# Differential cross-attention followed by a ternary-weight feed-forward layer

A Trainium2 kernel in raw Bass, and a series of changes to it. Each change is traced through the code, then its result is given.

Setup transposes the weights and the context through PSUM, stores split keys and values in `k_store` and `v_store`, and turns the two feed-forward weights into ternary tiles. The main part then runs 16 blocks of 512 rows, in which PE forms scores, attention sums and projections in the eight banks of `ps`, act takes exponentials and high halves, dve and pool take low halves and norms, and sp moves data. `STEPS` interleaves the eight query groups of a block with queries of the next block; groups 2k and 2k+1 are the two maps of one differential pair, combined by `normalise`. Order between engines comes from hand-written semaphore counts, which the blocks scale by the block index through `wait`.

## The inputs

The reference program's inputs, by name, type and shape:

~~~text
x: float32 [4, 2048, 512]
ctx_1024: float32 [4, 154, 512]
L0_xattn_Wq: float32 [1024, 512]
L0_xattn_Wk: float32 [512, 512]
L0_xattn_Wv: float32 [256, 512]
L0_xattn_Wo: float32 [512, 512]
L0_xattn_lam: float32 []
L0_xattn_g: float32 [512]
L0_ffn_ln1_g: float32 [512]
L0_ffn_ln1_b: float32 [512]
L0_ffn_w1: float32 [2048, 512]
L0_ffn_b1: float32 [2048]
L0_ffn_ln2_g: float32 [2048]
L0_ffn_ln2_b: float32 [2048]
L0_ffn_w2: float32 [512, 2048]
L0_ffn_b2: float32 [512]
~~~

## The kernel

This version passes the check below. Parts that the changes do not touch are left out, as marked.

~~~python
import math
from contextlib import ExitStack
import concourse.bass as bass
from concourse import mybir
F32 = mybir.dt.float32
F16 = mybir.dt.float16
ALU = mybir.AluOpType
ACT = mybir.ActivationFunctionType
AX = mybir.AxisListType
P = 128
D = 512
KD = D // P
BATCH, T, S = 4, 2048, 154
H, KV, DH = 16, 8, 32
HID = 2048
JH = HID // P
TB = 512
TT = TB // P
NBLK = BATCH * T // TB
BLK_PER_BATCH = T // TB
UNITS = 2 * H
KUNITS = 2 * KV
QM = UNITS * DH // P
UPT = P // DH
SR = S - P
SPAD = P + DH
STK = 3 * DH
STKM = STK + 2
MSCALE = 64.0
WSCALE = 256.0
ASCALE = 16.0
PSCALE = 1024.0
VSCALE = 16.0
OSCALE = PSCALE * VSCALE
EPS = 1e-5
LAMBDA_INIT = 0.8 - 0.6 * math.exp(-0.3 * 12)
UPB = 3
TBLK = -(-UNITS // UPB)
NT = TT * TBLK
TSTEP = 4
ORDER = [m for p in range(QM // 2) for m in (p, p + QM // 2)]
STEPS = [(w[0], int(w[1])) for w in (
    "q0 q1 s0 q2 s1 v0 s2 v1 s3 v2 s4 a0 v3 q3 l0 s5 v4 q4 l1 s6 a1 v5 q5 s7 v6 a2 v7 a3").split()]
WFIRST = 13
PROLOGUE = [(w.rstrip("0123456789"), int(w.lstrip("tqmrxys") or 0)) for w in (
    " ".join(f"t{n}" for n in range(18)) + " xs t18 t19 xr t20 t21 xt t22 t23 q0 t24 t25 q1 t26 t27 q2 t28 t29 "
    "q3 t30 t31 q4 ys r0 m0 yr q5 m1 q6 q7 yt m2 m3").split()]
MSHARE = [range(0, 8), range(8, 20), range(20, 32), range(32, NT)]
QLATE = 6
WCHUNK = 4
TFIRST = 1
TLAST = TFIRST + -(-NT // TSTEP) - 1
PAIR = 2 * UPT
QDMA = 3 * UPT * 16
def key_unit(slot):
    u = UPT * ORDER[slot // UPT] + slot % UPT
    return u // H * KV + (u % H) // (H // KV)
def maxima_beside(j):
    first = TSTEP * (j - TFIRST)
    return list(range(max(first, 0), max(min(first + TSTEP, NT), 0)))
def wait(eng, sem, c, per, k):
    if isinstance(c, int) and c * per + k <= 0:
        return
    eng.wait_ge(sem, c * per + k)
def build(nc, x, ctx, wq, wk, wv, wo, lam, g, ln1_g, ln1_b, w1, b1, ln2_g, ln2_b, w2, b2, out):
    x_blk = x.rearrange("b t d -> (b t) d").rearrange("(c s p) d -> c p s d", s=TT, p=P)
    out_blk = out.rearrange("b t d -> (b t) d").rearrange("(c s p) d -> c p s d", s=TT, p=P)
    k_store = nc.dram_tensor("k_store", (STKM, KUNITS, BATCH, SPAD), F16, kind="Internal").ap()
    v_store = nc.dram_tensor("v_store", (BATCH, P, KV * DH + QM // 2 * P), F32, kind="Internal").ap()
    VM = KV * DH
    with ExitStack() as es:
        def sb(name, shape, dt):
            return es.enter_context(nc.sbuf_tensor(name, shape, dt))
        def sem(name):
            return es.enter_context(nc.semaphore(name))
        ps = es.enter_context(nc.psum_tensor("ps", [P, 8, 512], F32))
        B_SREST, B_Q, B_O, B_L = 4, 5, 6, 7
        def query_bank(n):
            return B_L if n in (1, QM - 1) else B_Q
        B_H = 4
        wqT_hi, wqT_lo = sb("wqT_hi", [P, KD, 2 * H * DH], F16), sb("wqT_lo", [P, KD, 2 * H * DH], F16)
        woT_hi, woT_lo = sb("woT_hi", [P, KD, D], F16), sb("woT_lo", [P, KD, D], F16)
        w1T, w2T = sb("w1T", [P, KD, HID], F16), sb("w2T", [P, JH, D], F16)
        ident, ident16 = sb("ident", [P, P], F32), sb("ident16", [P, P], F16)
# ... lines 85 to 88 left out
        NV = sum(n for _, n in vec_src)
# ... lines 90 to 107 left out
        NSTG = 5
# ... lines 109 to 113 left out
        def part(words):
            cut[0] += words
            assert cut[0] <= 2 * HID * D // P
            return arena[:, cut[0] - words:cut[0]]
# ... lines 118 to 139 left out
        attn_sq = attn_raw[:, 2 * TB:4 * TB].rearrange("p (b t) -> p b t", b=2)
        o_first, l_first, cross_a, cross_b, l_prod = (attn_raw[:, n * TB:(n + 1) * TB] for n in range(4, 9))
        sq_acc = sb("sq_acc", [P, TB], F32)
        negmaxT = sq_acc[0:2 * UNITS, 0:TB // 2].bitcast(F16)
        signs = attn_raw[:, 0:4 * TB].bitcast(F16).rearrange("p (n e t) -> p n e t", n=4, e=2)
        tern = attn_raw[:, 4 * TB:6 * TB].bitcast(F16).rearrange("p (n t) -> p n t", n=4)
        k16 = attn_raw[:, 0:KV * BATCH * SPAD // 2].bitcast(F16).rearrange(
            "p (m e b s) -> p m e b s", m=KUNITS // UPT, e=2, b=BATCH)
        vec_rows = sq_acc[0:NV, 0:P]
        v_new = attn_raw[:, 6 * TB:].rearrange("p (b n) -> p b n", b=2)
        bias_sums = attn_raw[:, TB:TB + 4 * JH].rearrange("p (e j) -> p e j", e=2)
        ln2_rows = attn_raw[0:4, 0:D]
        pick = sq_acc[0:4, P:3 * P].rearrange("p (e n) -> p e n", e=2)
        krows = k_att[0:2]
# ... lines 154 to 164 left out
        s_vec, s_vect, s_vecc = sem("vectors_loaded"), sem("vectors_transposed"), sem("vectors_copied")
        s_w = [sem(f"ffn_weights_loaded{n}") for n in range(2 * WCHUNK)]
        s_stage = [sem(f"stage_loaded{n}") for n in range(NSTG)]
        s_tile, s_tile_hi, s_tile_out = sem("tile_transposed"), sem("tile_hi"), sem("tile_out")
        s_gcol = sem("g_scaled")
        s_kv, s_k_hi, s_k_lo = sem("kv_product"), sem("k_hi"), sem("k_lo")
        s_kst, s_vst = sem("k_stored"), [sem("v_stored0"), sem("v_stored1")]
        s_krst, s_vnew = sem("key_rows_stored"), sem("v_new")
        s_krows, s_v0 = sem("key_rows"), sem("v_cleared")
        s_aabs = sem("abs_summed_by_scalar")
        s_abs, s_abssum, s_scale = sem("abs_summed"), sem("abs_total"), sem("scale_step")
        s_sign, s_ternT, s_ternC = sem("sign_ready"), sem("ternary_transposed"), sem("ternary_copied")
        s_tern = [sem("even_ternary_ready"), sem("odd_ternary_ready")]
# ... lines 178 to 207 left out
        N_KV_TILES = 2 * BATCH + D // P + VM // P
        KGRP = [(m, pair) for m in range(KUNITS * DH // P) for pair in range(BATCH // 2)]
        NTERN = 2 * JH
        NVEC = len(vec_src) + 2
        T_WQ, T_WO = N_KV_TILES, N_KV_TILES + QM
        TERN_BANK = (4, 6)
        WLAG = 1
        VEC_AT = N_KV_TILES - 3
        def keys_beside(n):
            return [g for g in range(len(KGRP)) if T_WQ + g // 2 == n]
        def sums_beside(n, odd):
            return [g for g in range(odd, 2 * WCHUNK, 2) if T_WQ + WLAG + g == n]
        def values_beside(n):
            return [b for b in range(BATCH) if T_WQ + len(KGRP) // 2 + b == n]
        def ternary_out(copy, n):
            src = ps[:, TERN_BANK[n % 2], 0:TB // 2].bitcast(F16).rearrange("p (k r) -> p k r", k=KD)
            if n < JH:
                return copy(w1T[:, :, n * P:(n + 1) * P], src)
            r, q = divmod(n - JH, KD)
            return copy(w2T[:, KD * q:KD * q + KD, r * P:(r + 1) * P], src)
        def ffn_piece(g):
            return arena[:, g * JH * D // WCHUNK:(g + 1) * JH * D // WCHUNK]
        def natural(n):
            if n < JH:
                return w1n[:, n, :], 0
            r, q = divmod(n - JH, KD)
            return w2n[:, r, q * D:(q + 1) * D], 1
        block = es.enter_context(nc.Block())
        @block.sync
        def _(sp):
            def store_keys(m):
                sp.wait_ge(s_k_lo, 2 * m + 2)
                for c3, e in enumerate((0, 0, 1)):
                    dst = k_store[DH * c3:DH * c3 + DH, UPT * m:UPT * m + UPT, :, :]
                    sp.dma_start(dst.rearrange("d u b s -> u d (b s)"), k16[:, m, e, :, :].rearrange(
                        "p b s -> p (b s)")).then_inc(s_kst, 16)
            def setup():
                for n, (src, rows, _, _) in enumerate(tiles):
                    if n >= NSTG:
                        sp.wait_ge(s_tile, n - NSTG + 1)
                    sp.dma_start(stage[0:rows, n % NSTG, :], src).then_inc(s_stage[n % NSTG], 16)
                    if n == VEC_AT:
                        for at, (src, n_rows) in zip(vec_at, vec_src):
                            sp.dma_start(vec_rows[at:at + n_rows, :], src.rearrange("(k p) -> k p", p=P)).then_inc(s_vec, 16)
                        sp.dma_start(neglam[:], lam.rearrange("(a b) -> a b", a=1).broadcast_to([P, 1])).then_inc(s_vec, 16)
                        sp.dma_start(out_const[:], b2.rearrange("(a d) -> a d", a=1).broadcast_to([P, D])).then_inc(s_vec, 16)
                    c = n - WFIRST
                    if 0 <= c < WCHUNK:
                        sp.dma_start(w1n[:, c * JH // WCHUNK:(c + 1) * JH // WCHUNK, :], w1.rearrange(
                            "(c r p) d -> c p r d", p=P, c=WCHUNK)[c]).then_inc(s_w[c], 16)
                    elif WCHUNK <= c < 2 * WCHUNK:
                        r = c - WCHUNK
                        sp.dma_start(w2n[:, r, :], w2.rearrange("(r p) h -> r p h", p=P)[r]).then_inc(s_w[c], 16)
                    if n == T_WQ:
                        sp.wait_ge(s_krows, 2)
                        for b in range(BATCH):
                            sp.dma_start(k_store[STK:STKM, :, b, :], krows).then_inc(s_krst, 16)
                    if 0 <= n - T_WQ - NSTG < KUNITS // UPT:
                        store_keys(n - T_WQ - NSTG)
                for b in range(BATCH):
                    sp.wait_ge(s_vnew, 9 * b + 9)
                    sp.dma_start(v_store[b], v_new[:, b % 2, :]).then_inc(s_vst[b % 2], 16)
                sp.wait_ge(s_sign, JH)
                load_x_in(0)
                sp.wait_ge(s_krst, 16 * BATCH)
                sp.wait_ge(s_kst, 16 * 3 * KUNITS // UPT)
                for half in range(2):
                    sp.wait_ge(s_vst[half], 16 * BATCH // 2)
                load_k_max(0, 0)
                load_kv_att(0, 0)
                load_x_in(1)
                sp.wait_ge(s_sign, NTERN)
            def batch_of(c):
                return c // BLK_PER_BATCH if isinstance(c, int) else sp.snap(c // BLK_PER_BATCH)
            def load_k_max(c, b):
                wait(sp, s_t, c, NT, 0)
                sp.dma_start(k_max[0:STKM], k_store[:, :, b, :]).then_inc(s_kmax, 16)
            def load_kv_att(c, b):
                wait(sp, s_pv, c, QM, 0)
                sp.dma_start(k_att[0:STKM], k_store[:, :, b, :]).then_inc(s_katt, 16)
                sp.dma_start(v_att[:], v_store[b]).then_inc(s_vatt, 16)
            def load_x_in(c):
                wait(sp, s_xt, c, TT, 0)
                sp.dma_start(x_in, x_blk[c]).then_inc(s_xin, 16)
            def load_x_res(c):
                wait(sp, s_stored, c, 16 * TT, 0)
                sp.dma_start(x_res, x_blk[c]).then_inc(s_xres, 16)
            def stack_queries(c, p, before):
# ... lines 296 to 299 left out
                for i in range(UPT):
                    slots = stack[:, PAIR * p:PAIR * (p + 1), :].rearrange("p (n i) t -> p n i t", n=2)
                    for c3, e in enumerate((0, 1, 0)):
                        sp.dma_start(slots[DH * c3:DH * c3 + DH, :, i, :],
                                     q_pair[p % 2][DH * i:DH * i + DH, :, e, :]).then_inc(s_qst[p % 2], 16)
            def stack_maxima(c):
                wait(sp, s_nmc, c, 1, 1)
                for e in range(2):
                    sp.dma_start(stack[STK + e:STK + e + 1, :, :],
                                 negmaxT[UNITS * e:UNITS * (e + 1), :]).then_inc(s_nmst, 16)
            def store(c):
                for tt in range(TT):
                    wait(sp, s_out, c, TT, tt + 1)
                    sp.dma_start(out_blk[c][:, tt, :], x_res[:, tt, :]).then_inc(s_stored, 16)
# ... lines 314 to 340 left out
        def _(pool):
            def setup():
                pool.memset(ident[:], 0.0).then_inc(s_ident0, 1)
                pool.wait_ge(s_ident0, 1)
                pool.affine_select(out=ident[:], in_=ident[:], compare_op=ALU.not_equal, fill=1.0, base=0,
                                   pattern=[[-1, P]], channel_multiplier=1).then_inc(s_ident, 1)
                pool.memset(neghalf[:], -0.5).then_inc(s_ident, 1)
                pool.wait_ge(s_ident, 2)
            def power(slot, ready, done, c, parts=1):
                for n in range(parts):
                    cols = slice(n * TT // parts, (n + 1) * TT // parts)
                    wait(pool, ready, c, parts, n + 1)
                    pool.tensor_tensor(rstd[:, slot, cols], var[:, slot, cols], neghalf[:, cols], ALU.pow).then_inc(done, 1)
            def q_lo(c, n):
                wait(pool, s_q_hi, c, QM, n + 1)
                pair = q_pair[n // 2 % 2]
                pool.tensor_tensor(pair[:, n % 2, 1, :], q32[:, n % 2, :], pair[:, n % 2, 0, :],
                                   ALU.subtract).then_inc(s_q_lo, 1)
            def sum_squares(c, mp):
                if mp == 0:
# ... lines 361 to 368 left out
            def add_constant(c):
                wait(pool, s_xhat2, c, TT, TT)
                for tt in range(TT):
                    ins = pool.tensor_tensor(x_res[:, tt, :], x_res[:, tt, :], out_const[:], ALU.add)
                ins.then_inc(s_const, 1)
# ... lines 374 to 403 left out
            def ternary(n):
                pool.wait_ge(s_sign, n + 1)
                if n >= 4:
                    pool.wait_ge(s_ternT, n - 3)
                pool.tensor_tensor(tern[:, n % 4, :], signs[:, n % 4, 0, :], signs[:, n % 4, 1, :],
                                   ALU.subtract).then_inc(s_tern[1], 1)
            setup()
            for at, (what, n) in enumerate(PROLOGUE):
# ... lines 412 to 427 left out
        def _(act):
            def setup():
                act.wait_ge(s_consts, 1)
                for n, (_, rows, kind, at) in enumerate(tiles):
                    act.wait_ge(s_tile, n + 1)
                    bank = ps[:, n % 4, :].rearrange("p (k r) -> p k r", k=KD)
                    if kind == "ctx":
                        b, r = at
                        act.copy(ctxT[:, :, b, r:r + rows], bank[:, :, 0:rows]).then_inc(s_tile_hi, 1)
                    elif kind in ("wk", "wv"):
                        dst = wkT if kind == "wk" else wvT
                        act.copy(dst[:, :, at * P:(at + 1) * P], bank).then_inc(s_tile_hi, 1)
                    elif kind == "wq":
                        act.mul(wqT_hi[:, :, at * P:(at + 1) * P], bank, WSCALE).then_inc(s_tile_hi, 1)
                    else:
                        act.wait_ge(s_gcol, 1)
                        for k in range(KD):
                            ins = act.activation(woT_hi[:, k, at * P:(at + 1) * P], bank[:, k, :], ACT.Identity,
                                                 scale=g_col[:, k:k + 1])
                        ins.then_inc(s_tile_hi, 1)
                    for g in keys_beside(n):
                        m, pair = KGRP[g]
                        act.wait_ge(s_kv, g + 1)
                        if g == 0:
                            act.wait_ge(s_v0, 1)
                        src = ps[:, 4 + g % 2, 0:2 * S].rearrange("p (b s) -> p b s", b=2)
                        act.copy(k16[:, m, 0, 2 * pair:2 * pair + 2, 0:S], src).then_inc(s_k_hi, 1)
                    for g in sums_beside(n, 0):
                        act.wait_ge(s_w[g], 16)
                        if g:
                            act.wait_ge(s_aabs, g // 2)
                        act.activation(q16[:].rearrange("p a b t -> p (a b t)"), ffn_piece(g), ACT.Abs,
                                       accum_out=wabs[:, g // WCHUNK, g % WCHUNK:g % WCHUNK + 1]).then_inc(s_aabs, 1)
            def x_hi(c):
                for tt in range(TT):
                    wait(act, s_xt, c, TT, tt + 1)
                    act.copy(xrows16[:, 0, :, tt * P:(tt + 1) * P],
                             ps[:, tt, :].rearrange("p (k t) -> p k t", k=KD)).then_inc(s_xt_hi, 1)
            def q_hi(c, n):
                p = n // 2
                wait(act, s_q, c, QM, n + 1)
                if n >= 2:
                    wait(act, s_q_lo, c, QM, n - 1)
                if n % 2 == 0:
                    wait(act, s_qst[p % 2], c, QDMA * QM // 4, QDMA * (p // 2))
                if n == 0:
                    wait(act, s_f1, c - 1, JH, 0)
                act.mul(q32[:, n % 2, :], ps[:, query_bank(n), :], 1.0 / WSCALE).then_inc(s_q32, 1)
                wait(act, s_q32, c, QM, n + 1)
                act.copy(q_pair[p % 2][:, n % 2, 0, :], q32[:, n % 2, :]).then_inc(s_q_hi, 1)
            def copy_first(c, gi):
                if gi % 2:
                    return
                wait(act, s_pv, c, QM, gi + 1)
                wait(act, s_ol2, c, KD, gi // 2)
                act.copy(o_first, ps[:, B_O, :])
                act.copy(l_first, ps[:, B_L, :]).then_inc(s_ol1, 1)
            def exponentials(c, gi):
                buf = gi % 2
                wait(act, s_s, c, 2 * QM, 2 * gi + 1)
                if gi >= 2:
                    wait(act, s_pv, c, QM, gi - 1)
                act.activation(probs[:, buf, 0:2, :], ps[:, 0:2, :], ACT.Exp).then_inc(s_p, 1)
                wait(act, s_s, c, 2 * QM, 2 * gi + 2)
                act.activation(probs[:, buf, 2:5, :], ps[:, 2:5, :], ACT.Exp).then_inc(s_p, 1)
                wait(act, s_p, c, 2 * QM, 2 * gi + 2)
                act.mul(p16[:, buf, 0, :], probs[:, buf, 4, :], PSCALE).then_inc(s_r_hi, 1)
            def attn_hi(c, mp):
                wait(act, s_att, c, KD, mp + 1)
# ... lines 497 to 505 left out
            def h_hi(c, ahead):
                wait(act, s_ht, c, 1, 1)
                if ahead:
                    wait(act, s_qst[0], c + 1, QDMA * QM // 4, QDMA * QM // 4)
                for k in range(KD):
                    act.activation(rows16[:, 0, k, :], ps[:, B_H + k, :], ACT.Identity,
                                   scale=g1_col[:, k:k + 1]).then_inc(s_ht_hi, 1)
# ... lines 513 to 525 left out
            def load_table(function):
                act.activation(table[:, 1:2], table[:, 0:1], function)
# ... lines 528 to 548 left out
            for what, n in PROLOGUE:
                if what == "t":
                    act.wait_ge(s_ternT, n + 1)
                    ternary_out(act.copy, n).then_inc(s_ternC, 1)
                elif what == "xt":
                    x_hi(0)
                elif what == "q":
                    q_hi(0, n)
                elif what == "yt":
                    x_hi(1)
            iteration(0, True, True)
            with act.Fori(1, NBLK - 2) as i:
                iteration(i, True, True)
            iteration(NBLK - 2, True, False)
            iteration(NBLK - 1, False, False)
        @block.vector
        def _(dve):
            def setup():
                dve.memset(ones[:], 1.0)
                dve.memset(ones_rest[:], 0.0)
                dve.memset(krows, MSCALE)
                dve.memset(k16.rearrange("p m e b s -> p (m e b) s")[:, :, S:SPAD], 0.0)
                dve.memset(table[:], 0.0)
                dve.memset(pick[:, 0, :], 0.0)
                dve.memset(v_new, 0.0).then_inc(s_v0, 1)
                dve.wait_ge(s_v0, 1)
                dve.memset(pick[0:2, 0, :], 1.0).then_inc(s_pick, 1)
                dve.wait_ge(s_pick, 1)
                dve.tensor_scalar(pick[:, 1, :], pick[:, 0, :], -1.0, 1.0, ALU.mult, ALU.add).then_inc(s_pick, 1)
                for i in range(UPT):
                    dve.memset(ones_rest[DH * i:DH * i + SR, DH * i:DH * i + DH], 1.0 / PSCALE)
                dve.memset(krows[:, :, S:SPAD], 0.0).then_inc(s_krows, 2)
                dve.wait_ge(s_ident, 2)
                dve.tensor_copy(ident16[:], ident[:]).then_inc(s_consts, 1)
# ... lines 583 to 588 left out
                for n, (_, rows, kind, at) in enumerate(tiles):
                    bank = ps[:, n % 4, :].rearrange("p (k r) -> p k r", k=KD)
                    if kind == "wq":
                        dve.wait_ge(s_tile_hi, n + 1)
                        cols = slice(at * P, (at + 1) * P)
                        dve.scalar_tensor_tensor(wqT_lo[:, :, cols], bank, WSCALE, wqT_hi[:, :, cols],
                                                 ALU.mult, ALU.subtract).then_inc(s_tile_out, 1)
                    elif kind == "wo":
                        dve.wait_ge(s_tile_hi, n + 1)
# ... lines 598 to 600 left out
                                                           woT_hi[:, k, cols], ALU.mult, ALU.subtract)
                        ins.then_inc(s_tile_out, 1)
                    for g in keys_beside(n):
                        m, pair = KGRP[g]
                        dve.wait_ge(s_k_hi, g + 1)
                        src = ps[:, 4 + g % 2, 0:2 * S].rearrange("p (b s) -> p b s", b=2)
                        dve.tensor_tensor(k16[:, m, 1, 2 * pair:2 * pair + 2, 0:S], src,
                                          k16[:, m, 0, 2 * pair:2 * pair + 2, 0:S], ALU.subtract).then_inc(s_k_lo, 1)
                    for g in sums_beside(n, 1):
                        dve.wait_ge(s_w[g], 16)
                        dve.tensor_reduce(wabs[:, g // WCHUNK, g % WCHUNK:g % WCHUNK + 1], ffn_piece(g), AX.X, ALU.add,
                                          apply_absolute_value=True).then_inc(s_abs, 1)
                    for b in values_beside(n):
                        dve.wait_ge(s_kv, len(KGRP) + b + 1)
                        if b >= 2:
                            dve.wait_ge(s_vst[b % 2], 16 * (b // 2))
                        bank = ps[:, 6 + b % 2, :]
                        dve.tensor_scalar(v_new[:, b % 2, 0:VM], bank[:, 0:VM], OSCALE, None, ALU.mult).then_inc(s_vnew, 1)
                        for e in range(2):
                            if e:
                                dve.wait_ge(s_vnew, 9 * b + 5)
                            for i in range(UPT):
# ... lines 623 to 626 left out
                                if e == 0:
                                    dve.tensor_scalar(hi, src, VSCALE, None, ALU.mult).then_inc(s_vnew, 1)
                                else:
                                    dve.scalar_tensor_tensor(lo, src, VSCALE, hi, ALU.mult, ALU.subtract).then_inc(s_vnew, 1)
                dve.tensor_copy(b1ln16[:, :, 0], b1ln_col).then_inc(s_b1ln, 1)
                for e, col in ((0, g2_col), (1, b2ln_col)):
                    ins = dve.tensor_copy(ln2_16[:, e, 0, :], col[:])
                ins.then_inc(s_l2, 1)
                dve.wait_ge(s_b1ln, 1)
                dve.tensor_tensor(b1ln16[:, :, 1], b1ln_col, b1ln16[:, :, 0], ALU.subtract).then_inc(s_b1ln, 1)
                dve.wait_ge(s_l2, 1)
                for e, col in ((0, g2_col), (1, b2ln_col)):
# ... lines 639 to 643 left out
                dve.wait_ge(s_scale, 1)
                dve.tensor_scalar(wmean[:], wtotal[:], 1.0 / (HID * D), EPS, ALU.mult, ALU.max).then_inc(s_scale, 1)
                dve.wait_ge(s_scale, 2)
                dve.reciprocal(wscale[:], wmean[:]).then_inc(s_scale, 1)
                dve.wait_ge(s_scale, 3)
                dve.reciprocal(wstep[:], wscale[:]).then_inc(s_scale, 1)
                dve.wait_ge(s_kst, 16 * 3 * KUNITS // UPT)
            def ternary(n):
                src, w = natural(n)
                if n >= 4:
                    dve.wait_ge(s_tern[n % 2], n // 2 - 1)
                dve.tensor_scalar(signs[:, n % 4, 0, :], src, wscale[:, w:w + 1], 0.5, ALU.mult, ALU.is_gt)
                dve.tensor_scalar(signs[:, n % 4, 1, :], src, wscale[:, w:w + 1], -0.5, ALU.mult,
                                  ALU.is_lt).then_inc(s_sign, 1)
                if n % 2:
                    n -= 1
                    dve.wait_ge(s_sign, n + 1)
                    if n >= 4:
                        dve.wait_ge(s_ternT, n - 3)
                    dve.tensor_tensor(tern[:, n % 4, :], signs[:, n % 4, 0, :], signs[:, n % 4, 1, :],
                                      ALU.subtract).then_inc(s_tern[0], 1)
            def ternary_vectors():
                dve.wait_ge(s_lnrow, 1)
# ... lines 667 to 691 left out
            def ln1_rows(c):
                wait(dve, s_rstd1, c, 1, 1)
                for tt in range(TT):
                    dve.tensor_scalar(x_in[:, tt, :], x_in[:, tt, :], mv[:, 0, tt, 0:1], rstd[:, 0, tt:tt + 1],
                                      ALU.subtract, ALU.mult).then_inc(s_xhat1, 1)
            def x_lo(c):
                for tt in range(TT):
                    wait(dve, s_xt_hi, c, TT, tt + 1)
                    cols = slice(tt * P, (tt + 1) * P)
                    dve.tensor_tensor(xrows16[:, 1, :, cols], ps[:, tt, :].rearrange("p (k t) -> p k t", k=KD),
                                      xrows16[:, 0, :, cols], ALU.subtract).then_inc(s_xt_lo, 1)
            def row_max(c, tb):
                b, tt = divmod(tb, TT)
                u0, u1 = UPB * b, min(UPB * b + UPB, UNITS)
                wait(dve, s_t, c, NT, tb + 1)
                dve.tensor_reduce(negmax[:, tt, u0:u1],
                                  ps[:, B_O + tb % 2, 0:(u1 - u0) * S].rearrange("p (u s) -> p u s", s=S),
                                  AX.X, ALU.max, negate=True).then_inc(s_tmax, 1)
            def split_maxima(c):
                wait(dve, s_tmax, c, NT, NT)
# ... lines 712 to 715 left out
                dve.scalar_tensor_tensor(negmax16[:, :, 1, :], negmax, 1.0 / MSCALE, negmax16[:, :, 0, :],
                                         ALU.mult, ALU.subtract).then_inc(s_nmlo, 1)
            def copy_maxima(c):
                wait(dve, s_nmt, c, 1, 1)
                wait(dve, s_nmst, c, 32, 0)
                dve.tensor_copy(negmaxT, ps[0:2 * UNITS, B_O, 0:TB // 2].bitcast(F16)).then_inc(s_nmc, 1)
            def rest_lo(c, gi):
                wait(dve, s_r_hi, c, QM, gi + 1)
                dve.scalar_tensor_tensor(p16[:, gi % 2, 1, :], probs[:, gi % 2, 4, :], PSCALE, p16[:, gi % 2, 0, :],
                                         ALU.mult, ALU.subtract).then_inc(s_r_lo, 1)
            def normalise(c, gi):
                mp = gi // 2
                if gi % 2 == 0:
                    return
                wait(dve, s_ol1, c, KD, mp + 1)
                wait(dve, s_pv, c, QM, gi + 1)
                wait(dve, s_att, c, KD, mp)
                dve.tensor_tensor(cross_b, ps[:, B_O, :], l_first, ALU.mult).then_inc(s_o2, 1)
                dve.tensor_tensor(cross_a, ps[:, B_L, :], o_first, ALU.mult)
                dve.tensor_tensor(l_prod, ps[:, B_L, :], l_first, ALU.mult).then_inc(s_ol2, 1)
                wait(dve, s_ol2, c, KD, mp + 1)
                dve.scalar_tensor_tensor(cross_a, cross_b, neglam[:, 0:1], cross_a, ALU.mult, ALU.add).then_inc(s_diff, 1)
                dve.reciprocal(l_prod, l_prod).then_inc(s_inv, 1)
                wait(dve, s_inv, c, KD, mp + 1)
                if mp >= 2:
                    wait(dve, s_sq, c, KD, mp - 1)
                dve.tensor_tensor(attn[:, mp % 2, :], cross_a, l_prod, ALU.mult).then_inc(s_att, 1)
            def attn_lo(c, mp):
                wait(dve, s_att_hi, c, KD, mp + 1)
                dve.scalar_tensor_tensor(attn16[:, 1, mp, :], attn[:, mp % 2, :], ASCALE / OSCALE, attn16[:, 0, mp, :],
                                         ALU.mult, ALU.subtract).then_inc(s_att_lo, 1)
            def mid_rows(c):
                wait(dve, s_rms, c, 1, 1)
                dve.tensor_scalar(var[:, 1, :], ps[:, B_O, 0:TT], 1.0 / D, EPS, ALU.mult, ALU.add).then_inc(s_var2, 1)
                wait(dve, s_rstd2, c, 1, 1)
                dve.tensor_scalar(rms_scale[:], rstd[:, 1, :], (1.0 - LAMBDA_INIT) / (ASCALE * WSCALE), None,
                                  ALU.mult).then_inc(s_rsc, 1)
                wait(dve, s_rsc, c, 1, 1)
                wait(dve, s_xres, c, 16, 16)
                def mid(half):
                    for tt in (2 * half, 2 * half + 1):
                        wait(dve, s_wo, c, TT, tt + 1)
                        dve.scalar_tensor_tensor(x_res[:, tt, :], ps[:, tt, :], rms_scale[:, tt:tt + 1],
                                                 x_res[:, tt, :], ALU.mult, ALU.add).then_inc(s_mid, 1)
                def variances(half):
                    tts = slice(2 * half, 2 * half + 2)
                    for tt in (2 * half, 2 * half + 1):
                        wait(dve, s_mid, c, TT, tt + 1)
                        dve.bn_stats(stats[:, 1, tt, :], x_res[:, tt, :]).then_inc(s_st2, 1)
                    wait(dve, s_st2, c, TT, 2 * half + 2)
                    dve.memset(gate[:], 0.0)
                    for tt in (2 * half, 2 * half + 1):
                        ins = dve.bn_aggr(mv[:, 1, tt, :], stats[:, 1, tt, :])
                    ins.then_inc(s_ag2, 1)
                    wait(dve, s_ag2, c, 2, half + 1)
                    dve.tensor_scalar(var[:, 2, tts], mv[:, 1, tts, 1], 1.0 + EPS, EPS * EPS, ALU.mult,
                                      ALU.add).then_inc(s_var3, 1)
# ... lines 773 to 776 left out
                for tt in range(TT):
                    wait(dve, s_rstd3, c, 2, tt // 2 + 1)
                    dve.tensor_scalar(xhat[:, tt, :], x_res[:, tt, :], mv[:, 1, tt, 0:1], rstd[:, 2, tt:tt + 1],
                                      ALU.subtract, ALU.mult).then_inc(s_xhat2, 1)
            def h_lo(c):
                for k in range(KD):
                    wait(dve, s_ht_hi, c, KD, k + 1)
                    dve.scalar_tensor_tensor(rows16[:, 1, k, :], ps[:, B_H + k, :], g1_col[:, k:k + 1],
                                             rows16[:, 0, k, :], ALU.mult, ALU.subtract).then_inc(s_ht_lo, 1)
            def gelu_lo(c, j):
                wait(dve, s_gg_hi, c, JH, j + 1)
                dve.scalar_tensor_tensor(gg16[:, j % 3, 1, :], gelu_t[:, j % 2, :], g2_col[:, j:j + 1],
                                         gg16[:, j % 3, 0, :], ALU.mult, ALU.subtract).then_inc(s_gg_lo, 1)
            def finish(c):
                G = 4
# ... lines 792 to 796 left out
                dve.scalar_tensor_tensor(var_g[:], ps[:, B_H, TT:2 * TT], 1.0 / HID, meansq_g[:], ALU.mult,
                                         ALU.subtract).then_inc(s_gstep, 1)
                wait(dve, s_gstep, c, G, 3)
                dve.tensor_scalar(var[:, 3, :], var_g[:], EPS, None, ALU.add).then_inc(s_gln, 1)
# ... lines 801 to 863 left out
        def _(pe):
            def setup():
                pe.wait_ge(s_ident, 2)
                for n, (_, rows, kind, at) in enumerate(tiles):
                    pe.wait_ge(s_stage[n % NSTG], 16 * (n // NSTG + 1))
                    if n >= 4:
                        pe.wait_ge(s_tile_hi, n - 3)
                        lo_read = sum(t[2] in ("wq", "wo") for t in tiles[:n - 3])
                        if lo_read:
                            pe.wait_ge(s_tile_out, lo_read)
                    for k in range(KD):
                        ins = pe.transpose(ps[:, n % 4, k * P:k * P + rows], stage[0:rows, n % NSTG, k * P:(k + 1) * P],
                                           ident[0:rows, 0:rows])
                    ins.then_inc(s_tile, 1)
                    if n == N_KV_TILES - 1:
                        pe.wait_ge(s_vec, 16 * NVEC)
                        pe.transpose(ps[:, 4, 0:NV], vec_rows, ident[0:NV, 0:NV]).then_inc(s_vect, 1)
                    for g in keys_beside(n):
                        m, pair = KGRP[g]
                        if g == 0:
                            pe.wait_ge(s_tile_hi, T_WQ - VM // P)
                            pe.wait_ge(s_vecc, 1)
                        if g >= 2:
                            pe.wait_ge(s_k_lo, g - 1)
                        for k in range(KD):
                            ins = pe.matmul(ps[:, 4 + g % 2, 0:2 * S], wkT[:, k, m * P:(m + 1) * P],
                                            ctxT[:, k, 2 * pair:2 * pair + 2, :], start=(k == 0), stop=(k == KD - 1))
                        ins.then_inc(s_kv, 1)
                    for b in values_beside(n):
                        if b == 0:
                            pe.wait_ge(s_tile_hi, T_WQ)
                        if b >= 2:
                            pe.wait_ge(s_vnew, 9 * (b - 1))
                        bank = ps[:, 6 + b % 2, :]
                        for k in range(KD):
                            pe.matmul(bank[:, 0:VM], ctxT[:, k, b, 0:P], wvT[:, k, :], start=(k == 0), stop=(k == KD - 1))
                        for i in range(UPT):
                            for k in range(KD):
                                ins = pe.matmul(bank[DH * i:DH * i + SR, VM:2 * VM], ctxT[:, k, b, P:S], wvT[:, k, :],
                                                start=(k == 0), stop=(k == KD - 1))
                        ins.then_inc(s_kv, 1)
                pe.wait_ge(s_abs, WCHUNK)
                pe.wait_ge(s_aabs, WCHUNK)
                pe.wait_ge(s_k_lo, len(KGRP))
                pe.matmul(ps[:, 5, 0:2 * WCHUNK], ones[:], wabs[:].rearrange("p w c -> p (w c)"), start=True,
                          stop=True).then_inc(s_abssum, 1)
                pe.wait_ge(s_consts, 1)
                pe.wait_ge(s_vnew, 9 * BATCH)
                pe.wait_ge(s_tile_hi, len(tiles))
                pe.wait_ge(s_tile_out, sum(t[2] in ("wq", "wo") for t in tiles))
            def ternary(n):
                pe.wait_ge(s_tern[n % 2], n // 2 + 1)
                if n >= 2:
                    pe.wait_ge(s_ternC, n - 1)
                for k in range(KD):
                    ins = pe.transpose(ps[:, TERN_BANK[n % 2], 0:TB // 2].bitcast(F16)[:, k * P:(k + 1) * P],
                                       tern[:, n % 4, k * P:(k + 1) * P], ident16[:])
                ins.then_inc(s_ternT, 1)
            def ternary_vectors():
# ... lines 923 to 939 left out
                ins.then_inc(s_spread, 1)
            def split_product(dst, w_hi, w_lo, r_hi, r_lo, first, last):
                pe.matmul(dst, w_hi, r_hi, start=first, stop=False)
                pe.matmul(dst, w_hi, r_lo, start=False, stop=False)
                return pe.matmul(dst, w_lo, r_hi, start=False, stop=last)
# ... lines 945 to 977 left out
            def transpose_maxima(c):
                wait(pe, s_nmlo, c, 1, 1)
                for tt in range(TT):
                    ins = pe.transpose(ps[:, B_O, 0:TB // 2].bitcast(F16)[:, tt * P:(tt + 1) * P],
                                       negmax16[:, tt, :, :].rearrange("p e u -> p (e u)"), ident16[:])
                ins.then_inc(s_nmt, 1)
# ... lines 984 to 997 left out
                    u = UPT * gi + i
                    ins = pe.matmul(ps[DH * i:DH * i + DH, B_SREST, :], k_att[0:STKM, key_unit(u), P:SPAD],
                                    stack[0:STKM, u, :], start=True, stop=True)
                ins.then_inc(s_s, 1)
            def values(c, gi, ahead):
                m, buf = ORDER[gi] % (QM // 2), gi % 2
                wait(pe, s_p, c, 2 * QM, 2 * gi + 2)
                if gi == 0:
                    wait(pe, s_vatt, c, 16, 16)
                elif gi % 2:
                    wait(pe, s_ol1, c, KD, gi // 2 + 1)
                else:
                    wait(pe, s_o2, c, KD, gi // 2)
                for i in range(UPT):
                    kv = (UPT * m + i) // (H // KV)
                    pe.matmul(ps[DH * i:DH * i + DH, B_O, :], v_att[:, kv * DH:(kv + 1) * DH], probs[:, buf, i, :],
                              start=True, stop=False)
                if gi % 2 == 0 and gi > 0:
                    wait(pe, s_ol2, c, KD, gi // 2)
                if gi == 0 and ahead:
                    wait(pe, s_q32, c + 1, QM, 2)
                for i in range(UPT):
                    pe.matmul(ps[DH * i:DH * i + DH, B_L, :], ones[:, 0:DH], probs[:, buf, i, :], start=True, stop=False)
                wait(pe, s_r_lo, c, QM, gi + 1)
                v_hi, v_lo = (v_att[:, VM:].bitcast(F16).rearrange("p (h n) -> p h n", h=2)[:, h, m * P:(m + 1) * P]
                              for h in range(2))
                split_product(ps[:, B_O, :], v_hi, v_lo, p16[:, buf, 0, :], p16[:, buf, 1, :], False, True)
                pe.matmul(ps[:, B_L, :], ones_rest[:], p16[:, buf, 0, :], start=False, stop=False)
                pe.matmul(ps[:, B_L, :], ones_rest[:], p16[:, buf, 1, :], start=False, stop=True).then_inc(s_pv, 1)
            def rms_sums(c):
                wait(pe, s_sqsum, c, KD - 1, KD - 1)
                wait(pe, s_o2, c, KD, KD)
                for tt in range(TT):
                    ins = pe.matmul(ps[:, B_O, tt:tt + 1], sq_acc[:, tt * P:(tt + 1) * P], ones[:, 0:1], start=True, stop=True)
                ins.then_inc(s_rms, 1)
            def out_projection(c, tt, pairs):
                wait(pe, s_att_lo, c, KD, pairs[-1] + 1)
                cols = slice(tt * P, (tt + 1) * P)
                for k in pairs:
                    ins = split_product(ps[:, tt, :], attn16[:, 0, k, cols], attn16[:, 1, k, cols], woT_hi[:, k, :],
                                        woT_lo[:, k, :], k == 0, k == KD - 1)
                if pairs[-1] == KD - 1:
                    ins.then_inc(s_wo, 1)
# ... lines 1041 to 1048 left out
            def hidden(c, j):
                if j >= 2:
                    wait(pe, s_gelu, c, JH, j - 1)
                for k in range(KD):
                    if j == 0:
                        wait(pe, s_ht_lo, c, KD, k + 1 if k else 2)
                    for e in range(2):
                        ins = pe.matmul(ps[:, B_H + j % 2, :], w1T[:, k, j * P:(j + 1) * P], rows16[:, e, k, :],
                                        start=(k == 0 and e == 0), stop=(k == KD - 1 and e == 1))
                ins.then_inc(s_f1, 1)
            def ffn_out(c, j, ahead2=False):
                wait(pe, s_gg_lo, c, JH, j + 1)
                if j == 0 and ahead2:
# ... lines 1062 to 1074 left out
            def iteration(i, ahead, ahead2):
                for what, n in STEPS:
                    if what == "q" and ahead:
                        queries(i + 1, n)
                    elif what == "s":
                        scores(i, n)
                    elif what == "v":
                        values(i, n, ahead)
                for tt in range(TT):
                    out_projection(i, tt, (0, 1, 2))
                out_projection(i, 0, (3,))
                out_projection(i, 1, (3,))
                rms_sums(i)
                out_projection(i, 2, (3,))
                out_projection(i, 3, (3,))
                if ahead:
                    for n in range(QLATE, QM):
                        if n == QM - 1:
                            wait(pe, s_ol2, i, KD, KD)
                        queries(i + 1, n)
                h_transposes(i, ahead)
# ... lines 1096 to 1142 left out
_INS = ["x", "ctx_1024", "L0_xattn_Wq", "L0_xattn_Wk", "L0_xattn_Wv", "L0_xattn_Wo", "L0_xattn_lam", "L0_xattn_g",
        "L0_ffn_ln1_g", "L0_ffn_ln1_b", "L0_ffn_w1", "L0_ffn_b1", "L0_ffn_ln2_g", "L0_ffn_ln2_b", "L0_ffn_w2",
        "L0_ffn_b2"]
def kernel(**inputs):
# ... lines 1147 to 1151 left out
    for name in _INS:
# ... lines 1153 to 1156 left out
        args.append(nc.dram_tensor(f"in_{name}", a.shape, mybir.dt.from_np(a.dtype), kind="ExternalInput").ap())
    out = nc.dram_tensor("out", (BATCH, T, D), F32, kind="ExternalOutput").ap()
# ... lines 1159 to 1161 left out
~~~

## The check

Each version is built for the chip and then run in the instruction-level simulator with its race detector on. The run must end, and the outputs must be finite and agree with the reference within bounds. A version can fail by a data race (a PSUM bank conflict among them), a semaphore race, a deadlock, NaN or inf, wrong values, a read of memory that it has not written, or a refusal by the build. The simulator fills memory that was never written with NaN and refuses most reads of bytes that still belong to an earlier tile.

## Change 1, to the kernel above

~~~diff
--- before.py
+++ after.py
@@ -75,6 +75,8 @@
             return es.enter_context(nc.semaphore(name))
         ps = es.enter_context(nc.psum_tensor("ps", [P, 8, 512], F32))
         B_SREST, B_Q, B_O, B_L = 4, 5, 6, 7
+        def value_banks(gi):
+            return (B_SREST, TT - 1) if gi == QM - 1 else (B_O, B_L)
         def query_bank(n):
             return B_L if n in (1, QM - 1) else B_Q
         B_H = 4
@@ -727,12 +729,13 @@
                 mp = gi // 2
                 if gi % 2 == 0:
                     return
+                b_o, b_l = value_banks(gi)
                 wait(dve, s_ol1, c, KD, mp + 1)
                 wait(dve, s_pv, c, QM, gi + 1)
                 wait(dve, s_att, c, KD, mp)
-                dve.tensor_tensor(cross_b, ps[:, B_O, :], l_first, ALU.mult).then_inc(s_o2, 1)
-                dve.tensor_tensor(cross_a, ps[:, B_L, :], o_first, ALU.mult)
-                dve.tensor_tensor(l_prod, ps[:, B_L, :], l_first, ALU.mult).then_inc(s_ol2, 1)
+                dve.tensor_tensor(cross_b, ps[:, b_o, :], l_first, ALU.mult).then_inc(s_o2, 1)
+                dve.tensor_tensor(cross_a, ps[:, b_l, :], o_first, ALU.mult)
+                dve.tensor_tensor(l_prod, ps[:, b_l, :], l_first, ALU.mult).then_inc(s_ol2, 1)
                 wait(dve, s_ol2, c, KD, mp + 1)
                 dve.scalar_tensor_tensor(cross_a, cross_b, neglam[:, 0:1], cross_a, ALU.mult, ALU.add).then_inc(s_diff, 1)
                 dve.reciprocal(l_prod, l_prod).then_inc(s_inv, 1)
@@ -1001,23 +1004,26 @@
                 ins.then_inc(s_s, 1)
             def values(c, gi, ahead):
                 m, buf = ORDER[gi] % (QM // 2), gi % 2
+                b_o, b_l = value_banks(gi)
                 wait(pe, s_p, c, 2 * QM, 2 * gi + 2)
                 if gi == 0:
                     wait(pe, s_vatt, c, 16, 16)
+                elif gi == QM - 1:
+                    pass
                 elif gi % 2:
                     wait(pe, s_ol1, c, KD, gi // 2 + 1)
                 else:
                     wait(pe, s_o2, c, KD, gi // 2)
                 for i in range(UPT):
                     kv = (UPT * m + i) // (H // KV)
-                    pe.matmul(ps[DH * i:DH * i + DH, B_O, :], v_att[:, kv * DH:(kv + 1) * DH], probs[:, buf, i, :],
+                    pe.matmul(ps[DH * i:DH * i + DH, b_o, :], v_att[:, kv * DH:(kv + 1) * DH], probs[:, buf, i, :],
                               start=True, stop=False)
                 if gi % 2 == 0 and gi > 0:
                     wait(pe, s_ol2, c, KD, gi // 2)
                 if gi == 0 and ahead:
                     wait(pe, s_q32, c + 1, QM, 2)
                 for i in range(UPT):
-                    pe.matmul(ps[DH * i:DH * i + DH, B_L, :], ones[:, 0:DH], probs[:, buf, i, :], start=True, stop=False)
+                    pe.matmul(ps[DH * i:DH * i + DH, b_l, :], ones[:, 0:DH], probs[:, buf, i, :], start=True, stop=False)
                 wait(pe, s_r_lo, c, QM, gi + 1)
                 v_hi, v_lo = (v_att[:, VM:].bitcast(F16).rearrange("p (h n) -> p h n", h=2)[:, h, m * P:(m + 1) * P]
                               for h in range(2))
~~~

The change adds value_banks and uses it for the last group in normalise and in the opening matmuls of values, where that group's s_ol1 wait is dropped. Two things are to be checked: whether out_projection writes bank TT - 1 only after normalise has read it, and whether all matmuls of one accumulation in values write the bank that normalise reads.

After step `v7` PE runs `out_projection` for tt = 0 to 3 on pairs (0, 1, 2), waiting for `s_att_lo` 3 of the block. `attn_lo` for mp = 2 reaches that count, while `normalise` for group 7 is mp = 3 and reads bank `TT - 1`, 3. No printed wait holds the `start=True` matmul into bank 3 until those reads are done, so it can overtake them if dve takes `attn_lo` for mp = 2 first, as `a2` before `v7` in `STEPS` suggests. This is a fault, but `values` for group 7 stands earlier on PE.

There the opening matmuls go to banks 4 and 3, yet `split_product(ps[:, B_O, :], ...)` still writes bank 6. `copy_first` for group 6 reads bank 6 once `s_pv` is 7, which PE's last matmul of group 6 raises. With `s_ol1` 4 replaced by `pass`, PE has only `s_p` 16 and `s_r_lo` 8 left. Those come from group 7's `exponentials` and `rest_lo`, whose chain needs `s_s` 16 and `s_pv` 6, and `STEPS` lists `s7` before `v6`.

So the first `split_product` matmul writes bank 6 unordered with act's read, the collision the Trainium skill's PSUM page describes. The sums `normalise` reads are also incomplete.

Verdict: it fails with a data race.

Result: the version failed with a data race.

~~~text
PsumBankConflict: PSUM bank conflict (core 0): PE WRITE(ps) and the earlier Activation READ(ps) both use PSUM bank 6, partitions 0-31, and nothing orders them: the earlier instruction is Activation instruction #153 and engine PE is only synchronized with Activation instructions through #152. Two engines may not access one 2048-byte PSUM bank within the same 32-partition quadrant at the same time, reads included and whether or not their bytes overlap (here partitions 0-127 on Activation and 0-127 on PE): the bank is one single-ported RAM per partition and the hardware does not arbitrate. On trn2 the NEFF runs to completion and NRT reports TRAINIUM_NC_ERROR_TYPE_PSUM_COLLISION (NRT_EXEC_COMPLETED_WITH_ERR, code 1004), a colliding read can return corrupted data and a colliding Activation or DVE write is mostly dropped; measured for every pairing of a PE write, an Activation read or write and a DVE read or write in one block, clean across quadrants and across banks. Order the two with a semaphore wait, or put them on different banks. (neuron-cc's scheduler fences such pairs, in a pass concourse does not run; Tile serializes the accesses to each PSUM bank.)
[cut]
~~~

## Change 2, to the kernel above

~~~diff
--- before.py
+++ after.py
@@ -75,6 +75,8 @@
             return es.enter_context(nc.semaphore(name))
         ps = es.enter_context(nc.psum_tensor("ps", [P, 8, 512], F32))
         B_SREST, B_Q, B_O, B_L = 4, 5, 6, 7
+        def value_banks(gi):
+            return (B_SREST, TT - 1) if gi == QM - 1 else (B_O, B_L)
         def query_bank(n):
             return B_L if n in (1, QM - 1) else B_Q
         B_H = 4
@@ -1001,29 +1003,32 @@
                 ins.then_inc(s_s, 1)
             def values(c, gi, ahead):
                 m, buf = ORDER[gi] % (QM // 2), gi % 2
+                b_o, b_l = value_banks(gi)
                 wait(pe, s_p, c, 2 * QM, 2 * gi + 2)
                 if gi == 0:
                     wait(pe, s_vatt, c, 16, 16)
+                elif gi == QM - 1:
+                    pass
                 elif gi % 2:
                     wait(pe, s_ol1, c, KD, gi // 2 + 1)
                 else:
                     wait(pe, s_o2, c, KD, gi // 2)
                 for i in range(UPT):
                     kv = (UPT * m + i) // (H // KV)
-                    pe.matmul(ps[DH * i:DH * i + DH, B_O, :], v_att[:, kv * DH:(kv + 1) * DH], probs[:, buf, i, :],
+                    pe.matmul(ps[DH * i:DH * i + DH, b_o, :], v_att[:, kv * DH:(kv + 1) * DH], probs[:, buf, i, :],
                               start=True, stop=False)
                 if gi % 2 == 0 and gi > 0:
                     wait(pe, s_ol2, c, KD, gi // 2)
                 if gi == 0 and ahead:
                     wait(pe, s_q32, c + 1, QM, 2)
                 for i in range(UPT):
-                    pe.matmul(ps[DH * i:DH * i + DH, B_L, :], ones[:, 0:DH], probs[:, buf, i, :], start=True, stop=False)
+                    pe.matmul(ps[DH * i:DH * i + DH, b_l, :], ones[:, 0:DH], probs[:, buf, i, :], start=True, stop=False)
                 wait(pe, s_r_lo, c, QM, gi + 1)
                 v_hi, v_lo = (v_att[:, VM:].bitcast(F16).rearrange("p (h n) -> p h n", h=2)[:, h, m * P:(m + 1) * P]
                               for h in range(2))
-                split_product(ps[:, B_O, :], v_hi, v_lo, p16[:, buf, 0, :], p16[:, buf, 1, :], False, True)
-                pe.matmul(ps[:, B_L, :], ones_rest[:], p16[:, buf, 0, :], start=False, stop=False)
-                pe.matmul(ps[:, B_L, :], ones_rest[:], p16[:, buf, 1, :], start=False, stop=True).then_inc(s_pv, 1)
+                split_product(ps[:, b_o, :], v_hi, v_lo, p16[:, buf, 0, :], p16[:, buf, 1, :], False, True)
+                pe.matmul(ps[:, b_l, :], ones_rest[:], p16[:, buf, 0, :], start=False, stop=False)
+                pe.matmul(ps[:, b_l, :], ones_rest[:], p16[:, buf, 1, :], start=False, stop=True).then_inc(s_pv, 1)
             def rms_sums(c):
                 wait(pe, s_sqsum, c, KD - 1, KD - 1)
                 wait(pe, s_o2, c, KD, KD)
@@ -1081,6 +1086,8 @@
                     elif what == "v":
                         values(i, n, ahead)
                 for tt in range(TT):
+                    if tt == TT - 1:
+                        wait(pe, s_ol2, i, KD, KD)
                     out_projection(i, tt, (0, 1, 2))
                 out_projection(i, 0, (3,))
                 out_projection(i, 1, (3,))
~~~

The change sends all of the last group's matmuls in values to the banks from value_banks, drops that group's s_ol1 wait and adds an s_ol2 wait before out_projection's last row tile. Two things are to be checked: whether normalise reads the banks that values fills for that group, and whether exponentials has finished reading B_SREST and bank TT - 1 before values writes them.

For group 7 `value_banks` gives banks 4 and 3, and all matmuls of `values` now use `b_o` and `b_l`. `normalise` is untouched: it multiplies `ps[:, B_O, :]` and `ps[:, B_L, :]`, banks 6 and 7. The last matmuls into those banks are group 6's, so after `s_pv` 8 they still hold O6 and L6, the sums that `copy_first` put in `o_first` and `l_first`. `ORDER` makes groups 6 and 7 the two maps of pair 3.

`cross_b` becomes O6·L6, `cross_a` L6·O6, and `l_prod` L6·L6. `attn` for mp = 3 is then (1 + `neglam`)·O6/L6, where O6/L6 + `neglam`·O7/L7 is wanted. Group 7's sums are never used.

The second place holds. The second `Exp` of group 7 reads `ps[:, 2:5, :]`, banks 3 and 4 included, and brings `s_p` to 16, which `values` awaits before its first matmul. `normalise` waits for `s_ol1` 4, and PE writes bank 6 or 7 again only after `s_ol2` 4. The accesses are ordered, so no race stops the run, and one of four head groups is wrong in every block.

Verdict: it gives wrong values.

Result: the version gave wrong values.

~~~text
output 0 (4, 2048, 512): relative error 6.220e-02 (under 2e-2 is asked for); farthest at (2, 1262, 169): 0.6979698538780212 for 1.2120705842971802
~~~

## Change 3, to the kernel above

~~~diff
--- before.py
+++ after.py
@@ -75,6 +75,8 @@
             return es.enter_context(nc.semaphore(name))
         ps = es.enter_context(nc.psum_tensor("ps", [P, 8, 512], F32))
         B_SREST, B_Q, B_O, B_L = 4, 5, 6, 7
+        def value_banks(gi):
+            return (B_SREST, TT - 1) if gi == QM - 1 else (B_O, B_L)
         def query_bank(n):
             return B_L if n in (1, QM - 1) else B_Q
         B_H = 4
@@ -727,12 +729,13 @@
                 mp = gi // 2
                 if gi % 2 == 0:
                     return
+                b_o, b_l = value_banks(gi)
                 wait(dve, s_ol1, c, KD, mp + 1)
                 wait(dve, s_pv, c, QM, gi + 1)
                 wait(dve, s_att, c, KD, mp)
-                dve.tensor_tensor(cross_b, ps[:, B_O, :], l_first, ALU.mult).then_inc(s_o2, 1)
-                dve.tensor_tensor(cross_a, ps[:, B_L, :], o_first, ALU.mult)
-                dve.tensor_tensor(l_prod, ps[:, B_L, :], l_first, ALU.mult).then_inc(s_ol2, 1)
+                dve.tensor_tensor(cross_b, ps[:, b_o, :], l_first, ALU.mult).then_inc(s_o2, 1)
+                dve.tensor_tensor(cross_a, ps[:, b_l, :], o_first, ALU.mult)
+                dve.tensor_tensor(l_prod, ps[:, b_l, :], l_first, ALU.mult).then_inc(s_ol2, 1)
                 wait(dve, s_ol2, c, KD, mp + 1)
                 dve.scalar_tensor_tensor(cross_a, cross_b, neglam[:, 0:1], cross_a, ALU.mult, ALU.add).then_inc(s_diff, 1)
                 dve.reciprocal(l_prod, l_prod).then_inc(s_inv, 1)
@@ -1001,29 +1004,32 @@
                 ins.then_inc(s_s, 1)
             def values(c, gi, ahead):
                 m, buf = ORDER[gi] % (QM // 2), gi % 2
+                b_o, b_l = value_banks(gi)
                 wait(pe, s_p, c, 2 * QM, 2 * gi + 2)
                 if gi == 0:
                     wait(pe, s_vatt, c, 16, 16)
+                elif gi == QM - 1:
+                    pass
                 elif gi % 2:
                     wait(pe, s_ol1, c, KD, gi // 2 + 1)
                 else:
                     wait(pe, s_o2, c, KD, gi // 2)
                 for i in range(UPT):
                     kv = (UPT * m + i) // (H // KV)
-                    pe.matmul(ps[DH * i:DH * i + DH, B_O, :], v_att[:, kv * DH:(kv + 1) * DH], probs[:, buf, i, :],
+                    pe.matmul(ps[DH * i:DH * i + DH, b_o, :], v_att[:, kv * DH:(kv + 1) * DH], probs[:, buf, i, :],
                               start=True, stop=False)
                 if gi % 2 == 0 and gi > 0:
                     wait(pe, s_ol2, c, KD, gi // 2)
                 if gi == 0 and ahead:
                     wait(pe, s_q32, c + 1, QM, 2)
                 for i in range(UPT):
-                    pe.matmul(ps[DH * i:DH * i + DH, B_L, :], ones[:, 0:DH], probs[:, buf, i, :], start=True, stop=False)
+                    pe.matmul(ps[DH * i:DH * i + DH, b_l, :], ones[:, 0:DH], probs[:, buf, i, :], start=True, stop=False)
                 wait(pe, s_r_lo, c, QM, gi + 1)
                 v_hi, v_lo = (v_att[:, VM:].bitcast(F16).rearrange("p (h n) -> p h n", h=2)[:, h, m * P:(m + 1) * P]
                               for h in range(2))
-                split_product(ps[:, B_O, :], v_hi, v_lo, p16[:, buf, 0, :], p16[:, buf, 1, :], False, True)
-                pe.matmul(ps[:, B_L, :], ones_rest[:], p16[:, buf, 0, :], start=False, stop=False)
-                pe.matmul(ps[:, B_L, :], ones_rest[:], p16[:, buf, 1, :], start=False, stop=True).then_inc(s_pv, 1)
+                split_product(ps[:, b_o, :], v_hi, v_lo, p16[:, buf, 0, :], p16[:, buf, 1, :], False, True)
+                pe.matmul(ps[:, b_l, :], ones_rest[:], p16[:, buf, 0, :], start=False, stop=False)
+                pe.matmul(ps[:, b_l, :], ones_rest[:], p16[:, buf, 1, :], start=False, stop=True).then_inc(s_pv, 1)
             def rms_sums(c):
                 wait(pe, s_sqsum, c, KD - 1, KD - 1)
                 wait(pe, s_o2, c, KD, KD)
@@ -1081,6 +1087,8 @@
                     elif what == "v":
                         values(i, n, ahead)
                 for tt in range(TT):
+                    if tt == TT - 1:
+                        wait(pe, s_ol2, i, KD, KD)
                     out_projection(i, tt, (0, 1, 2))
                 out_projection(i, 0, (3,))
                 out_projection(i, 1, (3,))
~~~

The change moves the last group's sums to B_SREST and bank TT - 1 in values and normalise, drops that group's s_ol1 wait and adds an s_ol2 wait before out_projection's last row tile. Two things are to be checked: whether both banks stay untouched from exponentials' last read until normalise has read the sums, and whether later writes to B_O and B_L still follow copy_first's reads.

Group 7's second `Exp` reads `ps[:, 2:5, :]`, banks 3 and 4 included, and raises `s_p` to 16; `values` waits for 16 before its first matmul. PE's step between `s7` and `v7` is `v6`, on banks 6 and 7. In each of banks 4 and 3 `start=True` matmuls cover the four quadrants, and the `start=False` ones follow in the same bank. `normalise` reads both after `s_pv` 8, and its third product raises `s_ol2` to 4. VectorE's queue is strict FIFO, as the Trainium skill's PSUM page says, so that count covers all three reads. PE writes banks 0 to 2, then waits for `s_ol2` 4 before bank 3 and everything later.

`copy_first` for group 6 copies `B_O`, then `B_L`, and raises `s_ol1` to 4. Group 7 no longer writes those banks. `normalise` waits for `s_ol1` 4 before it raises `s_o2` or `s_ol2` to 4; `rms_sums` writes `B_O` after `s_o2` 4, and `queries(i + 1, 7)` writes `B_L` after `s_ol2` 4. PE raises `s_pv` 8 before the new wait, so `normalise` is not held by it.

Verdict: it passes the check.

Result: the version passed the check.
